# A change to a kernel

A Trainium2 kernel in raw Bass. Each change is traced through the code before it is run; then its result is given, and at the end why.

## The inputs

From the reference program:

~~~python
kernel_name = 'mk_adj_resnorm_d4_adj_64_d46c98'
~~~

The reference program's inputs, by name, type and shape:

~~~text
x: float32 [3327, 64]
adj: float32 [3327, 3327]
L0_gnn_W: float32 [64, 128]
L1_gnn_weight: float32 [64, 64]
L1_gnn_bias: float32 [64]
L2_gnn_W: float32 [128, 64]
L2_gnn_b: float32 [64]
L3_gnn_weight: float32 [64, 64]
L3_gnn_bias: float32 [64]
~~~

## The kernel

This version passes the check below. Parts that the changes do not touch are left out, as marked.

~~~python
import concourse.bass as bass
from concourse import mybir
from contextlib import ExitStack
import numpy as np
P = 128
N = 3327
NT = (N + P - 1) // P
NPAD = NT * P
C = 64
CA = C + 1
CW = 4
W = CW * P
CHUNKS = [(t, min(CW, NT - t)) for t in range(0, NT, CW)]
NC = len(CHUNKS)
NQ = NT // 2
# ... lines 16 to 29 left out
(OFF_ID, OFF_TRI, OFF_W0, OFF_W2) = (i * P for i in range(4))
(OFF_B1, OFF_B2, OFF_B3, OFF_W1, OFF_W3, OFF_MID, OFF_HINV, OFF_SPREAD) = (4 * P + i * C for i in range(8))
OFF_ROWS = OFF_SPREAD + P
OFF_SIGN = OFF_ROWS + P
NPAR = OFF_SIGN + 2
KF = C + 32
KR = KF + 2
GROUPS = [(0, 1, 6), (2, 3), (4, 5)]
POSTED = [c for g in GROUPS for c in g]
SHORT = GROUPS[0][2]
POST0 = {0: NT, 1: NT + 9, SHORT: NT + 18, 2: 2 * NT, 3: 2 * NT + NQ}
LATE = GROUPS[2]
READY = len(POST0)
RING = 8
MK = 5
# ... lines 45 to 69 left out
for J in range(CHUNKS[-1][0], NT):
    WIDEN_AT[J] = max(WIDEN_AT[J], POST2[-1] + POSTC2)
def adj_resnorm_program(nc, adjT, xin, xTin, params, out):
# ... lines 73 to 75 left out
    PAIRS = [(A, J, min(nt, J - I0 + 2) * P, min(nt, J - I0)) for A, (I0, nt) in enumerate(CHUNKS) for J in range(I0, NT, 2)]
# ... lines 77 to 93 left out
    LOADS = [("g", g, J) for g in range(len(GROUPS)) for J in reversed(range(NT))]
    NS = len(LOADS)
# ... lines 96 to 102 left out
    for n, (kind, k, _) in enumerate(LOADS):
# ... lines 104 to 111 left out
    with ctx:
        def sb(name, shape, dt=f32):
            return ctx.enter_context(nc.sbuf_tensor(name, shape, dt))
        def sem(name):
            return ctx.enter_context(nc.semaphore(name))
        par = sb("par", [P, NPAR])
        XA = sb("XA", [P, NT, CA])
        XB = sb("XB", [P, NT, CA])
        w8 = sb("w8", [P, NT, NPAD], u8)
# ... lines 121 to 125 left out
        pb = sb("pb", [P, 2 * CW * C + CW * KR + CW * C])
        WX = sb("WX", [P, P])
        flagX = sb("flagX", [P, 2, W], bf16)
        tri = sb("tri", [P, P], bf16)
# ... lines 130 to 132 left out
        small = sb("small", [P, 16, NT])
        cst = sb("cst", [P, 2])
        one = cst[:, 1:2]
        PS = ctx.enter_context(nc.psum_tensor("PS", [P, 8, W], f32))
        ident = par[:, OFF_ID:OFF_ID + P]
        b_all = lambda off, nt: par[:, off:off + C].unsqueeze(1).to_broadcast([P, nt, C])
        deg, dcl, rdeg0, rdeg2, x2, Bv, coef, Bc, n2, nrm, mean, var, std, rstd, Av, gap = (
            small[:, i, :] for i in range(16))
        sdot = rdeg0
        place = lambda J: (slice(J % 2 * C, (J % 2 + 1) * C), slice(J // 2 * P, (J // 2 + 1) * P))
# ... lines 143 to 151 left out
        ws = CHUNKS[SHORT][1] * P
        mask_short = [extra[:, ws + i * P:ws + (i + 1) * P].bitcast(bf16) for i in range(MK)]
        sum_short = extra[:, 0:ws]
        short = lambda n: mirror[:, n % RING * ws:(n % RING + 1) * ws]
        sums = [scratch[:, i:i + 2, :].rearrange("p a w -> p (a w)") for i in (MK, MK + 2)]
        WB = NT * P // 2
        wide = [scratch[:, :, :].rearrange("p a w -> p (a w)")[:, i * WB:(i + 1) * WB].bitcast(i16) for i in range(WR)]
        widebf = [scratch[:, :, :].rearrange("p a w -> p (a w)")[:, i * WB:(i + 1) * WB].bitcast(bf16) for i in range(WR)]
        outT = ring[:, 0:2, :].rearrange("p a w -> p (a w)").rearrange("p (b w) -> p b w", w=W)
        odd = mirror[0:C, NPAD - W:NPAD]
# ... lines 162 to 165 left out
        z2 = pb[:, 2 * CW * C + CW * KR:].rearrange("p (t c) -> p t c", c=C)
        dev = pb[:, 2 * CW * C:3 * CW * C].rearrange("p (t c) -> p t c", c=C)
        zv = scratch[:, 16, :].rearrange("p (t a c) -> p t a c", a=2, c=C)
        spread = par[:, OFF_ROWS:OFF_ROWS + P]
        s_par, s_x, s_xTin, s_out = sem("s_par"), sem("s_x"), sem("s_xTin"), sem("s_out")
        s_ld = [sem(f"s_ld{i}") for i in range(RING)]
# ... lines 172 to 179 stand in the diff
            sem("q_" + n) for n in ("cosh", "u", "v", "flag", "lv", "sinh", "r", "y", "L", "h", "hT", "kd", "kt", "agg"))
        s_mc, s_scaled, s_go1, s_fl, s_wp, s_wc, s_pool = (
            sem("q_" + n) for n in ("mc", "scaled", "go1", "fl", "wp", "wc", "pool"))
        s_pacc, s_prow, s_ev, s_p1, s_t1, s_avx, s_pz, s_sq, s_pn, s_pe, s_fac, s_ry, s_mean, s_dev, s_pvar, s_rs, s_xr = (
            sem("p_" + n) for n in ("acc", "row", "ev", "p1", "t1", "avx", "z", "sq", "n2", "exp", "fac", "ry", "mean", "dev",
                                    "var", "rs", "xr"))
        s_n2, s_nrm, s_x1 = (sem("t_" + n) for n in ("n2", "nrm", "x1"))
        s_wdv, s_wac, s_l3, s_oTd, s_oTa, s_out3, s_y3, s_v3, s_sd3, s_o3 = (
            sem("t_" + n) for n in ("wdv", "wac", "l3", "oTd", "oTa", "out", "y", "var", "std", "o"))
        s_odd, s_mid, s_rs3, s_yc3 = (sem("t_" + n) for n in ("odd", "mid", "rs", "yc"))
        block = ctx.enter_context(nc.Block())
        def bc(ap, nt, c=C):
            return ap.unsqueeze(2).to_broadcast([P, nt, c])
        ACC = {0: 0, 2: 4}
        slot = lambda n: ring[:, n % RING, :]
        WACT = [J for J in range(NT) if J % 3 == 2]
        WDVE = [J for J in range(NT) if J % 3 != 2]
# ... lines 197 to 200 left out
        def within(c):
            return slice(c % 2 * W, c % 2 * W + CHUNKS[c][1] * P)
        def nth(st, c):
            return POSTED.index(c) if st == 0 else c
        count_bank = lambda c: 4 if c == SHORT else 2 + c % 2
        group_of = lambda c: min(g for g in range(len(GROUPS)) if c in GROUPS[g])
        @block.sync
        def _(sp):
            sp.dma_start(XA[:, :, 0:C], xin).then_inc(s_x, 16)
            sp.dma_start(par[:, :], params).then_inc(s_par, 16)
            for n, (kind, k, q) in enumerate(LOADS):
                if n == RING:
                    sp.dma_start(stack0[C:2 * C, 0:NPAD], xTin).then_inc(s_xTin, 16)
                m = n - RING
                if m >= 0:
                    mk, mi, mq = LOADS[m]
                    if mk == "p":
                        sp.wait_ge(s_kd, mi + 1)
                    elif mk == "m":
                        if MIRRORS[mi] > 0:
                            sp.wait_ge(s_kt, MIRRORS[mi])
# ... lines 222 to 227 stand in the diff
                            sp.wait_ge(S_[2]["grp"], m - L2_BASE + 1)
                if kind == "g":
                    I0 = CHUNKS[GROUPS[k][0]][0]
                    sp.dma_start(slot(n), adjT[q * P:(q + 1) * P, I0 * P:I0 * P + 2 * W]).then_inc(s_ld[n % RING], 16)
                    if SHORT in GROUPS[k]:
                        I0 = CHUNKS[SHORT][0]
                        sp.dma_start(short(n), adjT[q * P:(q + 1) * P, I0 * P:I0 * P + ws]).then_inc(s_ls[n % RING], 16)
                elif kind == "c":
                    I0, nt = CHUNKS[k]
                    J0 = NT - 2 - 2 * q
                    dst = slot(n).rearrange("p (j w) -> p j w", j=2)[:, :, 0:nt * P]
                    src = adjT[J0 * P:(J0 + 2) * P, I0 * P:(I0 + nt) * P].rearrange("(j p) w -> p j w", p=P)
                    sp.dma_start(dst, src).then_inc(s_ld[n % RING], 16)
                elif kind == "p":
                    A, J, w, _ = PAIRS[k]
                    I0 = CHUNKS[A][0]
                    dst = slot(n).rearrange("p (j w) -> p j w", j=2)[:, :, 0:w]
                    src = adjT[J * P:(J + 2) * P, I0 * P:I0 * P + w].rearrange("(j p) w -> p j w", p=P)
                    sp.dma_start(dst, src).then_inc(s_ld[n % RING], 16)
                else:
                    A, J, _, nm = PAIRS[k]
                    I0 = CHUNKS[A][0]
                    if nm:
                        dst = slot(n)[:, 0:nm * 2 * P].rearrange("p (b f) -> p b f", f=2 * P)
                        src = adjT[I0 * P:(I0 + nm) * P, J * P:(J + 2) * P].rearrange("(b p) f -> p b f", p=P)
                        sp.dma_start(dst, src).then_inc(s_ld[n % RING], 16)
            for g, (I0, nt) in enumerate(G3):
                sp.wait_ge(s_o3, g + 1)
                sp.dma_start(out[:, I0:I0 + nt, :], XA[:, I0:I0 + nt, 0:C]).then_inc(s_out, 16)
            sp.wait_ge(s_out, 16 * len(G3))
        def arrived(eng, n):
            eng.wait_ge(s_ld[n % RING], ARRIVE[n])
        def short_arrived(eng, n):
            eng.wait_ge(s_ls[n % RING], 16 * (n // RING + 1))
        @block.gpsimd
        def _(pool):
# ... lines 264 to 268 left out
            def link(ins):
                chain[0] += 1
                ins.then_inc(s_pool, 1)
                pool.wait_ge(s_pool, chain[0])
            def dot(A):
# ... lines 274 to 278 left out
                g.tensor_tensor(sq[:, 0:nt, 0:C - 1], zv[:, 0:nt, 0, 0:C - 1], XB[:, I0:I0 + nt, 1:C], ALU.mult).then_inc(s_p1, 1)
                t1 = yb[:, 0:nt, :]
                link(g.tensor_tensor(t1, zv[:, 0:nt, 1, :], bc(Bc[:, I0:I0 + nt], nt), ALU.mult))
                g.tensor_tensor(t1, t1, b_all(OFF_B1, nt), ALU.add).then_inc(s_t1, 1)
            def total(A):
# ... lines 284 to 288 left out
                g.tensor_tensor(y, z2[:, 0:nt, :], yb[:, 0:nt, :], ALU.add).then_inc(s_pz, 1)
                pool.wait_ge(s_pz, A + 1)
                g.tensor_tensor(sq[:, 0:nt, :], y, y, ALU.mult).then_inc(s_sq, 1)
            def residual(A):
# ... lines 293 to 296 left out
                g.tensor_tensor(y, y, XB[:, I0:I0 + nt, 0:C], ALU.add).then_inc(s_ry, 1)
# ... lines 298 to 302 left out
                if A > 0:
                    pool.wait_ge(s_pvar, A)
                g.tensor_tensor(dev[:, 0:nt, :], y, y, ALU.mult).then_inc(s_dev, 1)
            def normalise(A):
                I0, nt = CHUNKS[A]
# ... lines 308 to 313 stand in the diff
                    dot(A)
                for A in due(SUM_STEP, s):
                    total(A)
                for A in due(EXP_STEP, s):
                    residual(A)
# ... lines 319 to 323 left out
                if 0 <= p < NP_:
                    w = PAIRS[p][2]
                    pool.wait_ge(s_h, p + 1)
                    arrived(pool, L1_BASE + 2 * p)
# ... lines 328 to 331 left out
                    g.tensor_tensor(kdb[p % 2][:, :, 0:w], yl[p % 3][:, :, 0:w],
                                    slot(L1_BASE + 2 * p).rearrange("p (j w) -> p j w", j=2)[:, :, 0:w],
                                    ALU.mult).then_inc(s_kd, 1)
            for c, (I0, nt) in enumerate(CHUNKS):
                y = XA[:, I0:I0 + nt, 0:C]
                pool.wait_ge(s_rs3, c + 1)
                nc.gpsimd.tensor_tensor(y, y, bc(rstd[:, I0:I0 + nt], nt), ALU.mult).then_inc(s_o3, 1)
        @block.vector
        def _(dve):
            chain = [0]
            def link(ins):
                chain[0] += 1
                ins.then_inc(s_dve, 1)
                dve.wait_ge(s_dve, chain[0])
            v = nc.vector
            def centre(y, lo, hi):
                link(v.reduce_sum(mean[:, lo:hi], y, AX))
                link(v.tensor_scalar(mean[:, lo:hi], mean[:, lo:hi], 1.0 / C, None, ALU.mult))
                return v.tensor_tensor(y, y, bc(mean[:, lo:hi], hi - lo), ALU.subtract)
            def refine(lo, hi):
                ve, r, t = std[:, lo:hi], rstd[:, lo:hi], mean[:, lo:hi]
                link(v.tensor_scalar(ve, var[:, lo:hi], 1.0 / C, LN_EPS, ALU.mult, ALU.add))
                link(v.tensor_tensor(t, r, r, ALU.mult))
                link(v.tensor_tensor(t, t, ve, ALU.mult))
                link(v.tensor_scalar(t, t, -0.5, 1.5, ALU.mult, ALU.add))
                link(v.tensor_tensor(r, r, t, ALU.mult))
            def norm_last(y, dst, lo, hi, refined=False):
                if refined:
                    refine(lo, hi)
                else:
                    link(v.reciprocal(rstd[:, lo:hi], std[:, lo:hi]))
                return v.tensor_tensor(dst, y, bc(rstd[:, lo:hi], hi - lo), ALU.mult)
            def post_b(st, c):
                I0, nt = CHUNKS[c]
                hi = I0 + nt
                q = S_[st]
                X = XA[:, I0:hi, 0:C]
                y, s = yb[:, 0:nt, :], sq[:, 0:nt, :]
                z = PS[:, 6, 0:nt * 2 * C].rearrange("p (t a c) -> p t a c", a=2, c=C)
                dve.wait_ge(q["z"], nth(st, c) + 1)
                if st == 0:
                    if c != LATE[1]:
                        hd = I0 + 2 * CW if c == LATE[0] else hi
                        link(v.tensor_copy(deg[:, I0:hd], PS[:, 7, 0:hd - I0]))
                    link(v.tensor_scalar(rdeg0[:, I0:hi], deg[:, I0:hi], 1.0, None, ALU.add))
                    link(v.tensor_scalar(rdeg2[:, I0:hi], rdeg0[:, I0:hi], 1.0, None, ALU.max))
# ... lines 378 to 385 stand in the diff
                    link(v.tensor_tensor(y, y, b_all(OFF_B2, nt), ALU.add))
                    link(v.tensor_scalar(y, y, 0.0, None, ALU.max))
                    link(v.tensor_tensor(s, y, y, ALU.mult))
                    v.reduce_sum(n2[:, I0:hi], s, AX).then_inc(s_n2, 1)
                    dve.wait_ge(s_nrm, c + 1)
                    link(v.tensor_scalar(nrm[:, I0:hi], nrm[:, I0:hi], 1e-12, None, ALU.max))
# ... lines 392 to 398 stand in the diff
                if c == 0:
                    dve.wait_ge(s_xT2c, NC)
                v.tensor_tensor(gramM[0:C, I0 * P:(I0 + nt) * P], PS[0:C, ACC[2] + c % 2, 0:nt * P], odd[:, 0:nt * P],
                                ALU.add).then_inc(S_[2]["accT"], 1)
            def post_c(st, c):
                I0, nt = CHUNKS[c]
                hi = I0 + nt
                q = S_[st]
# ... lines 407 to 413 stand in the diff
                x = XB[:, I0:hi, 0:C]
                last = XB[:, I0:hi, C - 1:C].to_broadcast([P, nt, C - 1])
                link(v.scalar_tensor_tensor(dst[:, 0:nt, 0:C - 1], last, -1.0 / 9.0, x[:, :, 0:C - 1], ALU.mult, ALU.add))
            def gram_features(c):
# ... lines 418 to 424 stand in the diff
                link(v.reciprocal(g, t))
                if nth(0, c) > 0:
                    dve.wait_ge(S_[0]["xT"], nth(0, c))
                dst = rf
                hyperbolic(dst, c)
                v.scalar_tensor_tensor(dst[:, 0:nt, 0:C - 1], dst[:, 0:nt, 0:C - 1], -2.0, bc(g, nt, C - 1), ALU.mult, ALU.mult)
                dve.wait_ge(S_[0]["new"], nth(0, c) + 1)
                v.tensor_tensor(dst[:, 0:nt, C - 1:C], XB[:, I0:hi, C:CA], g.unsqueeze(2), ALU.mult)
                v.tensor_scalar(dst[:, 0:nt, C + 1:KR:KF - C], bc(B, nt, 2), 0.0, 0.5, ALU.is_lt,
                                ALU.subtract).then_inc(S_[0]["fac"], 1)
            def support(c):
# ... lines 436 to 446 left out
                X = XB[:, I0:I0 + nt, 0:C]
                link(v.tensor_tensor(X, X, b_all(OFF_B3, nt), ALU.add))
                centre(X, I0, I0 + nt).then_inc(s_y3, 1)
# ... lines 450 to 452 left out
            v.tensor_copy(tri[:, :], par[:, OFF_TRI:OFF_TRI + P])
            v.tensor_scalar(rest[:, :], par[:, OFF_TRI:OFF_TRI + P], -1.0, -1.0, ALU.mult, ALU.add).then_inc(s_cst, 1)
            def moving(A):
# ... lines 456 to 458 left out
                for h in range(2):
                    rows, _ = place(I0 + h)
                    src = gramM[rows, I0 // 2 * P:(I0 + nt) // 2 * P].rearrange("p (t f) -> p t f", f=P)
                    for d in range(2):
                        dst = gramX[d * C:(d + 1) * C, A % 2, 0:nt * P].rearrange("p (t f) -> p t f", f=P)[:, h:nt:2, :]
                        v.tensor_scalar(dst, src, par[rows, OFF_SIGN:OFF_SIGN + 1], None, ALU.mult)
                v.tensor_scalar(flagX[C:KR, A % 2, 0:nt * P], flagM[:, I0 * P:(I0 + nt) * P],
                                par[C:KR, OFF_SIGN + 1:OFF_SIGN + 2], None, ALU.mult).then_inc(s_mc, 1)
            def hooks(n):
                for c in POST0:
                    if n - POST0[c] == 6:
# ... lines 470 to 476 stand in the diff
                    return
                chunks = GROUPS[LOADS[n][1]]
                if n >= MK:
                    dve.wait_ge(s_cnt, COUNTED[(n - MK + 1, GROUPS[LOADS[n - MK + 1][1]][-1])])
                if SHORT in chunks:
                    short_arrived(dve, n)
                    v.tensor_scalar(mask_short[n % MK], short(n), 0.0, None, ALU.not_equal)
                arrived(dve, n)
                v.tensor_scalar(maskb[n % MK], slot(n), 0.0, None, ALU.not_equal).then_inc(s_mask, 1)
            mask(0)
            for n, (_, g, J) in enumerate(LOADS[0:NS]):
                mask(n + 1)
# ... lines 489 to 504 stand in the diff
                    dve.wait_ge(s_cnt, COUNTED[(NT - 1, SHORT)])
                    dve.wait_ge(S_[0]["xTc"], 1)
                    moving(0)
            def coefficients():
                dve.wait_ge(S_[0]["new"], NC)
# ... lines 510 to 517 left out
            def flush(f):
# ... lines 519 to 528 left out
                else:
                    v.tensor_tensor(dst, src, dst, ALU.add).then_inc(s_fl, 1)
            def row_factor(A):
# ... lines 532 to 536 left out
                link(v.scalar_tensor_tensor(Av[:, lo:hi].unsqueeze(2), sdot[:, lo:hi].unsqueeze(2), -2.0, U, ALU.mult, ALU.add))
# ... lines 538 to 544 left out
            def tangent_factor(A):
# ... lines 546 to 551 left out
                v.tensor_tensor(Av[:, lo:hi], std[:, lo:hi], rstd[:, lo:hi], ALU.mult).then_inc(s_fac, 1)
# ... lines 553 to 558 left out
            def row_variance(A):
                lo, nt = CHUNKS[A]
                dve.wait_ge(s_dev, A + 1)
                v.reduce_sum(var[:, lo:lo + nt], dev[:, 0:nt, :], AX).then_inc(s_pvar, 1)
            def scaled(lo, hi):
                v.tensor_tensor(XA[:, lo:hi, 0:C], XB[:, lo:hi, 1:CA], bc(gap[:, lo:hi], hi - lo), ALU.mult).then_inc(s_scaled, 1)
            dve.wait_ge(S_[0]["grp"], NS)
            v.memset(mirror[C:2 * C, 0:2 * P], 0.0)
            scaled(0, CHUNKS[LATE[0]][0])
            for s in range(-1, END):
                p = s - 2
                if 0 <= p < NP_ and PAIRS[p][3]:
# ... lines 571 to 573 left out
                    arrived(dve, L1_BASE + 2 * p + 1)
                    if p > 0:
                        dve.wait_ge(s_agg, p)
                    v.tensor_tensor(tiles(ktb), tiles(PS[:, 6:8, :]),
                                    slot(L1_BASE + 2 * p + 1)[:, 0:2 * wm].rearrange("p (b j f) -> p j b f", j=2, f=P),
# ... lines 579 to 589 left out
                p = s
                if 0 <= p < NP_:
                    w = PAIRS[p][2]
                    y = yl[p % 3][:, :, 0:w]
                    dve.wait_ge(s_sinh, p + 1)
                    dve.wait_ge(s_flag, p + 1)
# ... lines 596 to 601 stand in the diff
                    u = ub[p % 2][:, :, 0:w]
                    dve.wait_ge(s_u, p + 1)
                    v.scalar_tensor_tensor(u, cosh(p, w), 1.0, u, ALU.add, ALU.mult).then_inc(s_v, 1)
# ... lines 605 to 618 stand in the diff
                        moving(A)
                for A in due(DOT_STEP, s):
                    row_factor(A)
                for A in due(SUM_STEP, s):
                    norm_square(A)
                for A in due(NORM_STEP, s):
# ... lines 625 to 629 left out
            def widen(J):
                if J >= WR:
                    dve.wait_ge(s_l3, DECAYED[(J - WR, NB - 1)])
                v.tensor_scalar(wide[J % WR], w8[:, J, :], float(P), None, ALU.mult).then_inc(s_wdv, 1)
# ... lines 634 to 636 left out
            for g in range(END2 + SPLIT2):
                for c in after2(ACCT2, g):
                    sum_halves(c)
                for c in after2(POSTB2, g):
                    post_b(2, c)
# ... lines 642 to 648 left out
            dve.wait_ge(s_l3, DECAYED[(NT - 1, 1)])
            v.tensor_copy(outT[:, 1, :], PS[:, 1, :]).then_inc(s_oTd, 1)
            dve.wait_ge(s_l3, DECAYED[(NT - 1, 3)])
            v.tensor_copy(outT[0:C, 3, 0:CHUNKS[-1][1] * P], PS[0:C, 3, 0:CHUNKS[-1][1] * P]).then_inc(s_oTd, 1)
            dve.wait_ge(s_y3, NC)
            def spread(c):
                I0, nt = CHUNKS[c]
                dve.wait_ge(s_v3, c + 1)
                v.reduce_sum(var[:, I0:I0 + nt], sq3(c), AX).then_inc(s_mid, 1)
            def scale(c):
                I0, nt = CHUNKS[c]
                dve.wait_ge(s_sd3, c + 1)
                v.reciprocal(rstd[:, I0:I0 + nt], std[:, I0:I0 + nt]).then_inc(s_rs3, 1)
            for c in range(NC + 2):
                if c < NC:
                    I0, nt = CHUNKS[c]
                    dve.wait_ge(s_out3, c + 1)
                    v.tensor_tensor(XA[:, I0:I0 + nt, 0:C], final(c).rearrange("p (t c) -> p t c", c=C),
                                    XB[:, I0:I0 + nt, 0:C], ALU.add).then_inc(s_yc3, 1)
# ... lines 668 to 672 left out
        def _(act):
            a = nc.scalar
            def copy_accT(st, c):
                nt = CHUNKS[c][1]
                if st == 0:
                    act.wait_ge(S_[0]["grp"], (group_of(c) + 1) * NT)
                    I0 = CHUNKS[c][0]
                    if c == SHORT:
                        a.copy(stack0[0:C, I0 * P:(I0 + 1) * P], PS[0:C, 5, 0:P])
                        a.copy(stack0[0:C, (I0 + 1) * P:(I0 + 2) * P], PS[C:2 * C, 5, 0:P]).then_inc(S_[0]["accT"], 1)
                        return
                    a.copy(stack0[0:C, I0 * P:(I0 + nt) * P],
                           PS[c % 2 * C:(c % 2 + 1) * C, ACC[0] + group_of(c) % 2, 0:nt * P]).then_inc(S_[0]["accT"], 1)
                else:
# ... lines 687 to 689 left out
                    a.copy(odd[:, 0:nt * P], PS[C:2 * C, ACC[2] + c % 2, 0:nt * P]).then_inc(s_odd, 1)
            def deviation(lo, hi, ready, n, done):
                act.wait_ge(ready, n)
                a.activation(std[:, lo:hi], var[:, lo:hi], ACT.Sqrt, bias=cst[:, 0:1], scale=1.0 / C).then_inc(done, 1)
            act_chain = [0]
            def link(ins):
                act_chain[0] += 1
                ins.then_inc(s_act, 1)
                act.wait_ge(s_act, act_chain[0])
            def squares(y, dst, lo, hi, done=None):
                for i in range(hi - lo):
                    last = a.activation(sq[:, i, :], y[:, i, :], ACT.Square, accum_out=dst[:, lo + i:lo + i + 1])
                if done is None:
                    link(last)
                else:
                    last.then_inc(done, 1)
            def norm_std(st, c):
# ... lines 707 to 710 left out
                act.wait_ge(S_[st]["var"], nth(st, c) + 1)
                squares(yb, var, I0, I0 + nt)
                if st == 0 and c in LATE:
                    link(a.activation(std[:, I0:I0 + nt], var[:, I0:I0 + nt], ACT.Ln, bias=cst[:, 0:1], scale=1.0 / C))
                    a.activation(rstd[:, I0:I0 + nt], std[:, I0:I0 + nt], ACT.Exp, scale=-0.5).then_inc(S_[0]["std"], 1)
                else:
# ... lines 717 to 729 stand in the diff
                if st == 0:
                    tiles = PS[0:C, 7, 0:nt * P].rearrange("p (t f) -> p t f", f=P)
                    for h in range(2):
                        rows, _ = place(I0 + h)
                        n = len(range(h, nt, 2))
                        dst = gramM[rows, I0 // 2 * P:(I0 // 2 + n) * P].rearrange("p (t f) -> p t f", f=P)
                        a.copy(dst, tiles[:, h:nt:2, :])
                    a.copy(flagM[:, I0 * P:(I0 + nt) * P], PS[C:KR, 7, 0:nt * P]).then_inc(S_[0]["xTc"], 1)
                else:
                    a.copy(gramM[0:C, I0 * P:(I0 + nt) * P], PS[0:C, 7, 0:nt * P]).then_inc(S_[2]["xTc"], 1)
            def hooks(n):
                for g in (0, 1):
                    if n == (g + 1) * NT:
                        for c in GROUPS[g]:
                            copy_accT(0, c)
# ... lines 745 to 758 stand in the diff
                    I0, nt = CHUNKS[c]
                    act.wait_ge(s_cnt, COUNTED[(n, c)])
                    a.activation(w8[:, J, I0 * P:(I0 + nt) * P], PS[:, count_bank(c), 0:nt * P], ACT.Relu).then_inc(s_w8, 1)
                hooks(n)
            for c in LATE:
                copy_accT(0, c)
            def acc_copy(A):
                lo, nt = CHUNKS[A]
                act.wait_ge(s_agg, LAST[A] + 1)
                a.copy(mirror[0:C, lo * P:(lo + nt) * P], PS[0:C, A % 2, 0:nt * P]).then_inc(s_pacc, 1)
            def rows_copy(A):
# ... lines 770 to 774 left out
                a.copy(z2[:, 0:nt, :], PS[:, 7, 0:nt * C].rearrange("p (t c) -> p t c", c=C))
                a.copy(scratch[:, 16, 0:nt * P], PS[:, 6, 0:nt * P]).then_inc(s_ev, 1)
            def exps(A):
# ... lines 778 to 780 left out
                link(a.activation(var[:, lo:hi], n2[:, lo:hi], ACT.Ln))
                a.activation(rstd[:, lo:hi], var[:, lo:hi], ACT.Exp, scale=-0.5)
                link(a.activation(nrm[:, lo:hi], var[:, lo:hi], ACT.Exp, scale=0.5))
                a.activation(std[:, lo:hi], nrm[:, lo:hi], ACT.Exp, scale=-2.0).then_inc(s_pe, 1)
            def inverse_deviation(A):
# ... lines 786 to 788 left out
                link(a.activation(std[:, lo:hi], var[:, lo:hi], ACT.Ln, bias=cst[:, 0:1], scale=1.0 / C))
                a.activation(rstd[:, lo:hi], std[:, lo:hi], ACT.Exp, scale=-0.5).then_inc(s_rs, 1)
            for s in range(-1, END):
                p = s
                if 0 <= p < NP_:
# ... lines 794 to 796 left out
                    a.activation(u, u, ACT.Ln, bias=SINH_FLOOR, scale=2.0 ** -SINH_SHIFT).then_inc(s_lv, 1)
# ... lines 798 to 804 left out
                    a.activation(y, u, ACT.Exp, bias=LOG_SHIFT, scale=0.5).then_inc(s_sinh, 1)
                if s == 1:
                    norm_std(0, LATE[1])
                    copy_xT(0, LATE[0])
# ... lines 809 to 811 left out
                if 0 <= p < NP_:
# ... lines 813 to 816 left out
                    a.activation(ub[p % 2][:, :, 0:w], cosh(p, w), ACT.Relu, bias=-1.0).then_inc(s_u, 1)
                p = s
                if 0 <= p < NP_:
                    w = PAIRS[p][2]
                    u, y = ub[p % 2][:, :, 0:w], yl[p % 3][:, :, 0:w]
                    act.wait_ge(s_sinh, p + 1)
# ... lines 823 to 830 stand in the diff
                    exps(A)
                for A in due(STD_STEP, s):
                    inverse_deviation(A)
                p = s
                if 0 <= p < NP_:
                    w = PAIRS[p][2]
# ... lines 837 to 844 stand in the diff
                if J >= WR:
                    act.wait_ge(s_l3, DECAYED[(J - WR, NB - 1)])
                a.activation(wide[J % WR], w8[:, J, :], ACT.Copy, scale=float(P)).then_inc(s_wac, 1)
            act.wait_ge(s_xr, NC)
            for J in WACT:
                if J < WR:
                    widen(J)
            for c in range(NC):
                I0, nt = CHUNKS[c]
                act.wait_ge(s_xT2, c + 1)
                a.copy(gramM[C:2 * C, I0 * P:(I0 + nt) * P], PS[0:C, 7, 0:nt * P]).then_inc(s_xT2c, 1)
# ... lines 856 to 865 left out
            act.wait_ge(s_l3, DECAYED[(NT - 1, 0)])
            a.copy(outT[:, 0, :], PS[:, 0, :]).then_inc(s_oTa, 1)
            act.wait_ge(s_l3, DECAYED[(NT - 1, 2)])
            a.copy(outT[:, 2, :], PS[:, 2, :]).then_inc(s_oTa, 1)
            for c, (I0, nt) in enumerate(CHUNKS):
# ... lines 871 to 874 left out
            deviation(CHUNKS[-1][0], NT, s_mid, NC, s_sd3)
        @block.tensor
        def _(pe):
            T = nc.tensor
            def project(st, c):
                I0, nt = CHUNKS[c]
                off = OFF_W0 if st == 0 else OFF_W2
                pe.wait_ge(S_[st]["accT"], nth(st, c) + 1)
                if st == 0:
                    pe.wait_ge(s_xTin, 16)
                    if nth(0, c) > 0 and c != LATE[1]:
                        pe.wait_ge(S_[0]["xTc"], nth(0, c))
                    pe.wait_ge(s_wc, 1)
                else:
                    pe.wait_ge(s_xT2c, c + 1)
                if nth(st, c) > 0:
                    pe.wait_ge(S_[st]["var"], nth(st, c))
                for i in range(nt):
                    cols = slice((I0 + i) * P, (I0 + i + 1) * P)
                    both = stack0[:, cols] if st == 0 else gramM[:, cols]
# ... lines 895 to 900 stand in the diff
                        last = T.matmul(PS[:, 7, i:i + 1], total[:, at + i * P:at + (i + 1) * P], one, start=True, stop=True)
                last.then_inc(S_[st]["z"], 1)
            def x_transposes(st, c):
                I0, nt = CHUNKS[c]
                pe.wait_ge(S_[st]["new" if st == 0 else "feat"], nth(st, c) + 1)
                if st == 0:
                    pe.wait_ge(S_[0]["fac"], nth(0, c) + 1)
                if nth(st, c) > 0:
                    pe.wait_ge(S_[st]["xTc"], nth(st, c))
                if st == 2 and c > 0:
                    pe.wait_ge(s_x1, c)
                for i in range(nt):
                    src = rf[:, i, :] if st == 0 else XB[:, I0 + i, 0:C]
                    rows = KR if st == 0 else C
                    last = T.transpose(PS[0:rows, 7, i * P:(i + 1) * P], src, ident)
                last.then_inc(S_[st]["xT"], 1)
            def supports(c):
# ... lines 918 to 921 left out
                for i in range(nt):
                    t = I0 + i
                    last = T.matmul(PS[:, 7, i * C:(i + 1) * C], gramM[0:C, t * P:(t + 1) * P],
                                    par[0:C, OFF_W3:OFF_W3 + C], start=True, stop=True)
                last.then_inc(S_[2]["sup"], 1)
            def hooks(n):
                for c in POST0:
                    if n - POST0[c] == 4:
                        project(0, c)
                    if n - POST0[c] == 10:
                        x_transposes(0, c)
            def products(n, c, first, last, tiles):
                w = CHUNKS[c][1] * P
                arrived(pe, n)
# ... lines 936 to 938 left out
                for half, (J, jj) in enumerate(tiles):
                    ins = T.matmul(PS[half * C:(half + 1) * C, ACC[2] + c % 2, 0:w], XA[:, J, 0:C],
                                   slot(n)[:, jj * W:jj * W + w], start=first, stop=last, skip_group_check=True)
                ins.then_inc(S_[2]["grp"], 1)
            def count(n, c, first):
                w = CHUNKS[c][1] * P
                mask = lambda m: mask_short[m % MK] if c == SHORT else maskb[m % MK][:, within(c)]
                bank = PS[:, count_bank(c), 0:w]
                if not first:
                    pe.wait_ge(s_w8, COUNTED[(n - 1, c)])
                    T.matmul(bank, rest[:, :], mask(n - 1), start=False, stop=False, skip_group_check=True)
                T.matmul(bank, tri[:, :], mask(n), start=first, stop=True, skip_group_check=True).then_inc(s_cnt, 1)
            def stage0():
                for n, (_, g, J) in enumerate(LOADS[0:NS]):
                    first, last = J == NT - 1, J == 0
                    pe.wait_ge(s_mask, n + 1)
                    if first and g > 0:
                        pe.wait_ge(s_w8, len([step for step in COUNTS if step[0] < n]))
                    for c in GROUPS[g]:
                        count(n, c, first)
                    if first and g >= 2:
                        pe.wait_ge(S_[0]["accT"], nth(0, GROUPS[g - 2][1]) + 1)
# ... lines 961 to 970 left out
            def decay(J, b):
# ... lines 972 to 976 left out
                for part in range(SPLIT):
                    for h in range(2):
                        if 2 * b + h < NC:
                            I0, nt = CHUNKS[2 * b + h]
                            last = T.matmul(PS[h * C:(h + 1) * C, b, 0:nt * P], s3[:, J, part, :],
                                            widebf[J % WR][:, I0 * P:(I0 + nt) * P], start=(J == 0 and part == 0),
                                            stop=(J == NT - 1 and part == SPLIT - 1), skip_group_check=True)
                last.then_inc(s_l3, 1)
# ... lines 985 to 1008 left out
            def own_transposes(c):
                I0, nt = CHUNKS[c]
                if c > 0:
                    pe.wait_ge(s_xT2c, c)
                for i in range(nt):
                    last = T.transpose(PS[0:C, 7, i * P:(i + 1) * P], XA[:, I0 + i, 0:C], ident)
                last.then_inc(s_xT2, 1)
            pe.wait_ge(s_par, 16)
            pe.wait_ge(s_x, 16)
            pe.wait_ge(s_cst, 2)
# ... lines 1019 to 1025 stand in the diff
                if n == 0:
                    pe.wait_ge(S_[0]["xTc"], NC)
                    pe.wait_ge(S_[0]["var"], NC)
                if n >= 1:
                    kind, i = BOTH[n - 1]
                    if kind == "r":
# ... lines 1032 to 1034 left out
            def distances(p):
                A, J, w, _ = PAIRS[p]
# ... lines 1037 to 1039 left out
                for j in range(2):
                    rows, cols = place(J + j)
                    last = T.matmul(cosh(p, w)[:, j, :], gramM[rows, cols], gramX[rows, A % 2, 0:w],
                                    start=True, stop=False, skip_group_check=True)
                last.then_inc(s_cosh, 1)
            def flags(p):
                A, J, w, _ = PAIRS[p]
                pe.wait_ge(s_v, p + 1)
                for j in range(2):
                    rows = slice(C + 32 * j, C + 32 * j + 2)
                    last = T.matmul(cosh(p, w)[:, j, :], flagM[32 * j:32 * j + 2, (J + j) * P:(J + j + 1) * P], flagX[rows, A % 2, 0:w],
                                    start=False, stop=True, skip_group_check=True)
                last.then_inc(s_flag, 1)
            def rows_of(A):
# ... lines 1054 to 1057 left out
                for i in range(nt):
                    both = mirror[:, (lo + i) * P:(lo + i + 1) * P]
                    T.matmul(PS[:, 6, i * P:(i + 1) * P], both, spread, start=True, stop=True)
                for i in range(0, nt, 2):
                    last = T.matmul(PS[:, 7, i * C:(i + 2) * C], gramM[:, (lo + i) // 2 * P:((lo + i) // 2 + 1) * P],
                                    WX[:, :], start=True, stop=True)
                last.then_inc(s_prow, 1)
            pe.wait_ge(S_[0]["xTc"], READY)
            pe.wait_ge(s_w8, len(COUNTS))
            for s in range(-1, END):
# ... lines 1068 to 1081 left out
                if 0 <= p < NP_:
# ... lines 1083 to 1097 left out
                    for j in range(2):
                        for i in range(w // P):
                            last = T.matmul(PS[0:C, A % 2, i * P:(i + 1) * P], XA[:, J + j, 0:C],
                                            kdb[p % 2][:, j, i * P:(i + 1) * P], start=(p == FIRST[A] and j == 0 and i == 0),
                                            stop=(p == LAST[A] and j == 1), skip_group_check=True)
                            if i < nm:
                                last = T.matmul(PS[C:2 * C, f % 2, ((J + j) % CW) * P:((J + j) % CW + 1) * P], XA[:, I0 + i, 0:C],
                                                ktb[:, j, i * P:(i + 1) * P], start=(J == FLUSH[f][1] and j == 0 and i == 0),
                                                stop=(i == nm - 1), skip_group_check=True)
                    last.then_inc(s_agg, 1)
# ... lines 1108 to 1110 left out
                if 0 <= p < NP_:
                    nm = PAIRS[p][3]
                    if nm:
                        pe.wait_ge(s_h, p + 1)
                        release(("h", p))
                        for j in range(2):
                            for i in range(nm):
                                last = T.transpose(PS[:, 6 + j, i * P:(i + 1) * P], yl[p % 3][:, j, i * P:(i + 1) * P], ident)
                        last.then_inc(s_hT, 1)
# ... lines 1120 to 1123 left out
            pe.wait_ge(S_[2]["var"], NC)
            pe.wait_ge(s_x1, NC)
            for c, (I0, nt) in enumerate(CHUNKS):
# ... lines 1127 to 1131 left out
                rows = slice(h * C, (h + 1) * C)
                for i in range(nt):
                    last = T.matmul(final(c)[:, i * C:(i + 1) * C], outT[rows, b, i * P:(i + 1) * P], par[rows, OFF_MID:OFF_MID + C],
                                    start=True, stop=True)
                last.then_inc(s_out3, 1)
_INPUTS = ("adjT", "xin", "xT", "params")
def kernel(x, adj, L0_gnn_W, L1_gnn_weight, L1_gnn_bias, L2_gnn_W, L2_gnn_b, L3_gnn_weight, L3_gnn_bias):
# ... lines 1139 to 1141 left out
    adjT = np.ascontiguousarray(np.pad(np.asarray(adj).T, ((0, pad), (0, pad))))
    xin = np.ascontiguousarray(np.pad(np.asarray(x), ((0, pad), (0, 0))).reshape(NT, P, C).transpose(1, 0, 2))
    tri = (100.0 * np.eye(P) - np.tril(np.ones((P, P)), -1)).astype(np.float32)
    rows = lambda b: np.broadcast_to(np.asarray(b), (P, C))
    tall = lambda w: np.pad(np.asarray(w), ((0, P - C), (0, 0)))
    twice = lambda w: np.concatenate([w, w])
    W0, W2 = np.asarray(L0_gnn_W).T, np.asarray(L2_gnn_W)
    none = np.zeros((C, C), np.float32)
    mid = (np.eye(C) - np.ones((C, C)) / C).astype(np.float32)
    hinv = np.concatenate([np.eye(C - 1) - 1.0 / 72.0, np.full((1, C - 1), -1.0 / 8.0)])
    hinv = np.pad(hinv, ((0, 0), (0, 1))).astype(np.float32)
    spread = np.eye(C, C, 1)
    spread[0:C - 1, 0] = -1.0
    spread = spread.astype(np.float32)
    sums = np.eye(C, dtype=np.float32)
    sums[0:C - 1, 0:C - 1] += 1.0
    sign = np.full((P, 2), -1.0, np.float32)
    sign[C - 1::C, 0] = 1.0
# ... lines 1160 to 1166 stand in the diff
    xT = np.ascontiguousarray(np.pad(np.asarray(x), ((0, pad), (0, 0))).T)
    arrays = {"adjT": adjT, "xin": xin, "xT": xT, "params": params}
    nc = bacc.Bacc("TRN2", target_bir_lowering=False, num_devices=1)
    args = [nc.dram_tensor(n, arrays[n].shape, mybir.dt.float32, kind="ExternalInput").ap() for n in _INPUTS]
    out = nc.dram_tensor("out", (P, NT, C), mybir.dt.float32, kind="ExternalOutput").ap()
    adj_resnorm_program(nc, *args, out)
    r = run_bass_kernel_spmd(nc, [arrays], core_ids=[0])
    y = np.asarray(r.results[0]["out"])
    return np.ascontiguousarray(y.transpose(1, 0, 2).reshape(NPAD, C)[:N])
~~~

## The check

Each version is built for the chip and then run in the instruction-level simulator with its race detector on. The run must end, and the outputs must be finite and agree with the reference within bounds. A version can fail by a data race, a semaphore race, a deadlock, NaN or inf, wrong values, a read of memory that it has not written, or a refusal by the build. The simulator fills memory that was never written with NaN and refuses most reads of bytes that still belong to an earlier tile. The race detector takes semaphore waits and drains, with what follows from them, as order. Queue order serves between TensorE's matmuls and transposes, except in the row-tile case below; on another engine it does not order a compute instruction's write after an earlier compute instruction's read, whatever the distance. It also counts as data races, when nothing orders them, two engines on one PSUM bank and 32-partition quadrant, reads included; two matmuls from different row tiles of one tiling mode into one bank and quadrant; and two Pool instructions in which different Q7 cores both read or both write the same 16 partitions, the cores being counted from each operand's start partition. A wait on an engine's compute instruction covers its earlier compute instructions. Most reads of SBUF or PSUM bytes last written under another tensor's name are refused, padding included.

## Change 1, to the kernel above

~~~diff
--- before.py
+++ after.py
@@ -172,8 +172,8 @@
         s_ls = [sem(f"s_ls{i}") for i in range(RING)]
         s_cst = sem("s_cst")
         s_dve, s_act = sem("s_dve"), sem("s_act")
-        s_mask, s_w8, s_cnt, s_sum, s_xT2, s_xT2c = (
-            sem("s_" + n) for n in ("mask", "w8", "cnt", "sum", "xT2", "xT2c"))
+        s_mask, s_w8, s_cnt, s_sum, s_psum, s_xT2, s_xT2c = (
+            sem("s_" + n) for n in ("mask", "w8", "cnt", "sum", "psum", "xT2", "xT2c"))
         S_ = {st: {n: sem(f"{n}{st}") for n in ("grp", "accT", "z", "var", "std", "feat", "x2", "fac", "new", "xT", "xTc",
                                                  "sup")} for st in (0, 2)}
         s_cosh, s_u, s_v, s_flag, s_lv, s_sinh, s_r, s_y, s_L, s_h, s_hT, s_kd, s_kt, s_agg = (
@@ -222,6 +222,7 @@
                     elif m < L1_BASE:
                         sp.wait_ge(s_mask, m + 1)
                         sp.wait_ge(s_sum, m + 1)
+                        sp.wait_ge(s_psum, m + 1)
                         sp.wait_ge(S_[0]["grp"], m + 1)
                     else:
                         if m - L2_BASE + 1 > 0:
@@ -308,6 +309,21 @@
                 y = XA[:, I0:I0 + nt, 0:C]
                 pool.wait_ge(s_rs, A + 1)
                 g.tensor_tensor(y, y, bc(rstd[:, I0:I0 + nt], nt), ALU.mult).then_inc(s_xr, 1)
+            for n, (_, k, J) in enumerate(LOADS[0:NS]):
+                if SHORT in GROUPS[k]:
+                    short_arrived(pool, n)
+                    acc, tile = sum_short, short(n)
+                else:
+                    arrived(pool, n)
+                    acc, tile = sums[k % 2][:, 2 * W - ws:2 * W], slot(n)[:, 2 * W - ws:2 * W]
+                if n > 0:
+                    pool.wait_ge(s_psum, n)
+                if J == NT - 1:
+                    if k >= 2:
+                        pool.wait_ge(S_[0]["z"], nth(0, GROUPS[k - 2][1]) + 1)
+                    g.tensor_copy(acc, tile).then_inc(s_psum, 1)
+                else:
+                    g.tensor_tensor(acc, acc, tile, ALU.add).then_inc(s_psum, 1)
             pool.wait_ge(s_par, 16)
             for s in range(-1, END):
                 for A in due(DOT_STEP, s):
@@ -378,8 +394,7 @@
                     link(v.reciprocal(rdeg0[:, I0:hi], rdeg0[:, I0:hi]))
                     link(v.reciprocal(rdeg2[:, I0:hi], rdeg2[:, I0:hi]))
                     link(v.tensor_tensor(y, z[:, :, 0, :], bc(rdeg0[:, I0:hi], nt), ALU.mult))
-                    link(v.tensor_tensor(y, z[:, :, 1, :], y, ALU.add))
-                    link(v.tensor_tensor(y, y, X, ALU.add))
+                    v.tensor_tensor(y, z[:, :, 1, :], y, ALU.add).then_inc(q["var"], 1)
                 else:
                     link(v.tensor_tensor(y, z[:, :, 0, :], bc(rdeg2[:, I0:hi], nt), ALU.mult))
                     link(v.tensor_tensor(y, z[:, :, 1, :], y, ALU.add))
@@ -392,7 +407,7 @@
                     link(v.reciprocal(nrm[:, I0:hi], nrm[:, I0:hi]))
                     link(v.tensor_tensor(y, y, bc(nrm[:, I0:hi], nt), ALU.mult))
                     link(v.tensor_tensor(y, y, X, ALU.add))
-                centre(y, I0, hi).then_inc(q["var"], 1)
+                    centre(y, I0, hi).then_inc(q["var"], 1)
             def sum_halves(c):
                 I0, nt = CHUNKS[c]
                 dve.wait_ge(s_odd, c + 1)
@@ -407,7 +422,13 @@
                 y, s = yb[:, 0:nt, :], sq[:, 0:nt, :]
                 new = XB[:, I0:hi, 0:C]
                 dve.wait_ge(q["std"], nth(st, c) + 1)
-                norm_last(y, new, I0, hi, st == 0 and c in LATE).then_inc(q["feat"], 1)
+                last = norm_last(y, new, I0, hi, st == 0 and c in LATE)
+                if st == 2:
+                    last.then_inc(q["feat"], 1)
+                else:
+                    link(v.tensor_tensor(x2[:, I0:hi], rstd[:, I0:hi], rstd[:, I0:hi], ALU.mult))
+                    link(v.tensor_tensor(x2[:, I0:hi], x2[:, I0:hi], var[:, I0:hi], ALU.mult))
+                    v.tensor_scalar(XB[:, I0:hi, C:CA], x2[:, I0:hi].unsqueeze(2), 1.0, None, ALU.add).then_inc(q["new"], 1)
             def hyperbolic(dst, c):
                 I0, nt = CHUNKS[c]
                 hi = I0 + nt
@@ -418,7 +439,6 @@
                 I0, nt = CHUNKS[c]
                 hi = I0 + nt
                 B, g, t = Bv[:, I0:hi], gap[:, I0:hi], Av[:, I0:hi]
-                dve.wait_ge(S_[0]["x2"], nth(0, c) + 1)
                 link(v.tensor_scalar(B, x2[:, I0:hi], -1.0, 1.0, ALU.mult, ALU.add))
                 link(v.scalar_tensor_tensor(t.unsqueeze(2), B.unsqueeze(2), -1.0, B.unsqueeze(2), ALU.mult, ALU.max))
                 link(v.tensor_scalar(t, t, MIN_GAP, None, ALU.max))
@@ -470,7 +490,6 @@
                         post_b(0, c)
                     if n - POST0[c] == 8:
                         post_c(0, c)
-                    if n - POST0[c] == 10:
                         gram_features(c)
             def mask(n):
                 if n >= NS:
@@ -489,16 +508,14 @@
                 total = sums[g % 2]
                 if n > 0:
                     dve.wait_ge(s_sum, n)
+                w = 2 * W if SHORT in GROUPS[g] else 2 * W - ws
+                total, tile = total[:, 0:w], slot(n)[:, 0:w]
                 if J == NT - 1:
                     if g >= 2:
                         dve.wait_ge(S_[0]["z"], nth(0, GROUPS[g - 2][1]) + 1)
-                    if SHORT in GROUPS[g]:
-                        v.tensor_copy(sum_short, short(n))
-                    v.tensor_copy(total, slot(n)).then_inc(s_sum, 1)
-                else:
-                    if SHORT in GROUPS[g]:
-                        v.tensor_tensor(sum_short, sum_short, short(n), ALU.add)
-                    v.tensor_tensor(total, total, slot(n), ALU.add).then_inc(s_sum, 1)
+                    v.tensor_copy(total, tile).then_inc(s_sum, 1)
+                else:
+                    v.tensor_tensor(total, total, tile, ALU.add).then_inc(s_sum, 1)
                 hooks(n)
                 if n == POST0[3]:
                     dve.wait_ge(S_[0]["z"], nth(0, SHORT) + 1)
@@ -596,6 +613,7 @@
                     v.scalar_tensor_tensor(y, cosh(p, w), 1.0, y, ALU.max, ALU.add).then_inc(s_y, 1)
                 if s == 1:
                     post_c(0, LATE[1])
+                    gram_features(LATE[1])
                 p = s + 1
                 if 0 <= p < NP_:
                     w = PAIRS[p][2]
@@ -605,14 +623,12 @@
                 if s == -1:
                     post_b(0, LATE[0])
                 if s == 0:
+                    post_b(0, LATE[1])
                     post_c(0, LATE[0])
-                    post_b(0, LATE[1])
                     gram_features(LATE[0])
-                if s == 1:
-                    gram_features(LATE[1])
-                if s == 4:
+                if s == 7:
                     scaled(CHUNKS[LATE[0]][0], NT)
-                if s == 5:
+                if s == 12:
                     coefficients()
                 for A in range(1, NC):
                     if MOVE_AT[A] == s:
@@ -717,13 +733,6 @@
                     deviation(I0, I0 + nt, S_[st]["var"], nth(st, c) + 1, S_[st]["std"])
                 if st == 0 and nth(0, c) == READY - 1:
                     a.preload_act_table_set(LOOP_FUNCTIONS)
-            def features(c):
-                I0, nt = CHUNKS[c]
-                hi = I0 + nt
-                act.wait_ge(S_[0]["feat"], nth(0, c) + 1)
-                squares(XB[:, I0:hi, 0:C], x2, I0, hi, S_[0]["x2"])
-                act.wait_ge(S_[0]["x2"], nth(0, c) + 1)
-                a.activation(XB[:, I0:hi, C:CA], x2[:, I0:hi].unsqueeze(2), ACT.Identity, bias=1.0).then_inc(S_[0]["new"], 1)
             def copy_xT(st, c):
                 I0, nt = CHUNKS[c]
                 act.wait_ge(S_[st]["xT"], nth(st, c) + 1)
@@ -745,14 +754,14 @@
                 for c in POST0:
                     if n - POST0[c] == 7:
                         norm_std(0, c)
-                    if n - POST0[c] == 9:
-                        features(c)
                     if n - POST0[c] == 11:
                         copy_xT(0, c)
             act.wait_ge(s_cst, 2)
             act.wait_ge(s_wp, 1)
             a.copy(spread[:, C:2 * C], PS[:, 6, 0:C])
             a.copy(WX[0:C, 0:C], PS[0:C, 6, C:2 * C])
+            a.copy(par[0:C, OFF_W0:OFF_W0 + C], PS[0:C, 7, 0:C])
+            a.copy(par[C:2 * C, OFF_W0 + C:OFF_W0 + 2 * C], PS[C:2 * C, 7, C:2 * C])
             a.copy(WX[C:2 * C, C:2 * C], PS[C:2 * C, 6, 2 * C:3 * C]).then_inc(s_wc, 1)
             for n, (_, g, J) in enumerate(LOADS[0:NS]):
                 for c in GROUPS[g]:
@@ -823,8 +832,6 @@
                     a.activation(u, u, ACT.Exp, bias=-LOG_SHIFT, scale=-0.5).then_inc(s_r, 1)
                 if s == 0:
                     norm_std(0, LATE[0])
-                if s == 1:
-                    features(LATE[1])
                 for A in due(ROWS_STEP, s):
                     rows_copy(A)
                 for A in due(NORM_STEP, s):
@@ -837,8 +844,6 @@
                     y = yl[p % 3][:, :, 0:w]
                     act.wait_ge(s_y, p + 1)
                     a.activation(y, y, ACT.Ln).then_inc(s_L, 1)
-                if s == 0:
-                    features(LATE[0])
                 if s == 1:
                     copy_xT(0, LATE[1])
             def widen(J):
@@ -895,6 +900,7 @@
                     last = T.matmul(PS[:, 6, i * 2 * C:(i + 1) * 2 * C], both, par[:, off:off + 2 * C], start=True, stop=True)
                 if st == 0:
                     pe.wait_ge(s_sum, (group_of(c) + 1) * NT)
+                    pe.wait_ge(s_psum, (group_of(c) + 1) * NT)
                     total = sum_short if c == SHORT else sums[group_of(c) % 2]
                     at = 0 if c == SHORT or c in LATE else within(c).start
                     for i in range(2 * CW if c == LATE[0] else 0 if c == LATE[1] else nt):
@@ -1019,7 +1025,13 @@
             T.matmul(PS[:, 6, 0:C], par[0:C, OFF_SPREAD:OFF_SPREAD + P], par[0:C, OFF_W1:OFF_W1 + C], start=True, stop=True)
             T.matmul(PS[0:C, 6, C:2 * C], par[0:C, OFF_HINV:OFF_HINV + C], par[0:C, OFF_W1:OFF_W1 + C], start=True, stop=True)
             T.matmul(PS[C:2 * C, 6, 2 * C:3 * C], par[0:C, OFF_HINV:OFF_HINV + C], par[0:C, OFF_W1:OFF_W1 + C],
-                     start=True, stop=True).then_inc(s_wp, 1)
+                     start=True, stop=True)
+            low, high = slice(0, C), slice(C, 2 * C)
+            T.matmul(PS[low, 7, 0:C], par[low, OFF_W0:OFF_W0 + C], par[low, OFF_MID:OFF_MID + C], start=True, stop=True)
+            T.matmul(PS[high, 7, C:2 * C], par[high, OFF_W0 + C:OFF_W0 + 2 * C], par[high, OFF_MID:OFF_MID + C],
+                     start=True, stop=False, skip_group_check=True)
+            T.matmul(PS[high, 7, C:2 * C], ident[high, high], par[high, OFF_MID:OFF_MID + C], start=False, stop=True,
+                     skip_group_check=True).then_inc(s_wp, 1)
             stage0()
             def release(use):
                 n = BOTH.index(use)
@@ -1160,7 +1172,7 @@
     sign[C:KR:KF - C, 1] = APART / 2
     sign[C + 1:KR:KF - C, 1] = -2 * APART
     params = np.ascontiguousarray(np.concatenate(
-        [np.eye(P, dtype=np.float32), tri, np.block([[W0[C:], none], [none, W0[:C]]]),
+        [np.eye(P, dtype=np.float32), tri, np.block([[W0[C:].T, none], [none, W0[:C].T]]),
          np.block([[W2[C:], none], [W2[C:], W2[:C]]]),
          rows(L1_gnn_bias), rows(L2_gnn_b), rows(L3_gnn_bias), tall(L1_gnn_weight), tall(L3_gnn_weight), twice(mid),
          tall(hinv), tall(twice(spread).T), twice(sums), np.zeros((P, C)), sign], axis=1).astype(np.float32))
~~~

### Trace

1. Hunks, in order.
 - New semaphore `s_psum`.
 - SP also waits `s_psum` before refilling a layer-0 slot.
 - Pool gains a loop over LOADS[0:NS]; it sums `short(n)` into `sum_short`, or the tail of `slot(n)` into the tail of `sums[k % 2]`.
 - `post_b`, st 0: adding X and `centre` go; `var` is incremented at the second product. `centre` moves under the else.
 - `post_c`, st 0: DVE computes x2 and the last XB column and increments `new`.
 - `gram_features` drops the `x2` wait.
 - The DVE hook runs `gram_features` at +8.
 - The DVE summing narrows its width.
 - The pair loop: `gram_features(LATE[1])` moves; at s == 0 `post_b(0, LATE[1])` moves above `post_c(0, LATE[0])`; `scaled` and `coefficients` move later.
 - ACT loses `features` and gains two copies from bank 7 into `par`.
 - PE `project` waits `s_psum`; PE adds three matmuls into bank 7; the W0 blocks in params are transposed.

2. Constants. N = 3327 gives NT = 26. CHUNKS has seven entries: 0 to 5 with nt = 4 and chunk 6 with nt = 2, starting at tile 24. So SHORT = 6, LATE = (4, 5), ws = 256, W = 512, READY = 5, and nth(0, 4) = 5, nth(0, 5) = 6.

3. Pool sums. For k = 0, Pool writes `sum_short` while DVE writes all 1024 columns of `sums[0]`. For k = 1 and 2, DVE writes columns 0:768 and Pool 768:1024, which are disjoint. At n = 0 `tensor_copy` initialises; at n = 1 the wait for 1 orders the read of `acc`; at n = 77 the wait is 77. At n = 52 (k = 2) Pool takes over the tail of `sums[0]`, which DVE wrote in k = 0. Is that ordered? `pool.wait_ge(S_[0]["z"], nth(0, 1) + 1)` waits for 2, and project(0, 1) itself waited `s_sum` 26. DVE's tail writes and PE's reads both precede. All operands are SBUF, so Pool may touch them.

4. Slot release. SP waits `s_mask`, `s_sum`, `s_psum` and `grp` at m + 1, covering Pool's new reads of `slot(n)` and `short(n)`. `project` waits both sums at 26, 52 or 78 before reading. Pool's waits depend on loads and `z`, while project's `s_psum` requirement concerns its own group, so no cycle shows.

5. The folded weights. `par[low, OFF_W0...]` now holds W0[C:].T as the stationary operand, so the product is W0[C:] @ mid. The high half gives W0[:C] @ mid, then `ident[high, high]` adds mid with start=False. mid is stored twice, so partitions 64 to 127 hold it. stack0's upper half is xT, so z[:, :, 1, :] is the centred x W + x, and z[:, :, 0, :] the centred neighbour part. A per-row factor keeps it centred, so dropping `centre` and X is sound algebra.
 Bank 7's low and high outputs come from different row tiles, but lie in quadrants 0–1 and 2–3. The Trainium skill's PSUM page says groups in different quadrants of one bank are independent. The second high matmul finds its bits set and adds. ACT reads after `s_wp`; the last copy carries `s_wc`, which `project` awaits before touching banks 6 and 7 or these weights.

6. The `new` path. x2 = rstd² · var, with var the raw sum of squares from `squares`, so it equals the squared norm. `norm_last` links its writes of rstd, and the linked x2 instruction after it covers the unlinked XB write, since a wait covers earlier instructions. `gram_features` then reads x2 and XB in order, and later awaits `new` before XB's last column. For chunk 0: `post_b` at +6, `norm_std` at +7, `post_c` and the features at +8, transposes at +10.

7. The s == 0 reorder. Both functions use one buffer: `y, s = yb[:, 0:nt, :], sq[:, 0:nt, :]`. Before the change, `post_c(0, 4)` consumed yb and only then `post_b(0, 5)` refilled it. Now DVE issues `post_b(0, 4)` at s = -1, then at s = 0 `post_b(0, 5)`, then `post_c(0, 4)`. Does anything hold back `post_b(0, 5)` until ACT's `squares(yb, var, ...)` of chunk 4 is done?
 - `post_b(0, 5)` waits only `z` >= 7. Its producer, project(0, 5), waits `var` >= 6, a DVE increment by `post_b(0, 4)`, which says nothing of ACT's reads. It skips `xTc` because c == LATE[1].
 - The `std` wait that used to order this, 6 in `post_c(0, 4)`, now comes after the overwrite.

8. Could waits of the pair loop supply the order? ACT runs `norm_std(0, LATE[0])` at s = 0, after that trip's `s_sinh`, `s_u` and `s_r` instructions. DVE's printed waits before `post_b(0, 5)` are `s_sinh` 1, `s_flag` 1 and `s_u` 2, all for ACT work issued ahead of `norm_std`; `s_flag` comes from PE after `s_v`, a DVE result. Part of the PE loop (lines 1068 to 1081), where project(0, 5) is called, is left out. The printed waits give no order, so ACT's four Square reads of yb and DVE's writes of yb for chunk 5 are free to overlap.

9. Suppose the timing were kind and ACT finished first. `post_c(0, 4)` still takes `norm_last(y, new, 16, 20, True)` from yb, which now holds chunk 5's rows. The 512 nodes of chunk 4 would get chunk 5's vectors scaled by chunk 4's rstd. `yb` has no parity index in either function or in `norm_std`, so a second buffer cannot save it. Wrong values are therefore certain on every schedule.

10. Deadlock there? `norm_std(0, 4)` needs `var` 6, given at s = -1, and `post_c(0, 4)` then finds `std` 6. Nothing circular appears. The later moves of `scaled` and `coefficients` do not touch yb.

11. Weighing. Steps 3 to 6 close. Step 7 leaves an unordered write of yb by DVE against reads by ACT, met in the pair loop at s = 0; step 9 makes the result wrong as well. The race detector would meet the race during the run, before any output is compared. The forecast is a data race on yb, with wrong values behind it.

Verdict before the run: it fails with a data race (chance of passing: 3 in 100).

### Result

The version failed with a data race.

~~~text
RaceCondition: Single-core race (core 0)
WRITE(pb) without proper synchronization with prior op READ(pb) which is Activation instruction #239, but this WRITE is only synchronized with Activation instructions through #237.
Prior Instruction I-3944 : ACT Activation wait:S[var0]>=6 out=[dt.float32@pb_set+256:[[1160, 128], [1, 64]], dt.float32@small_set+302:[[416, 128], [1, 1]]] in=[dt.float32@pb_set:[[1160, 128], [1, 64]], 0, 1, 0] func=ActivationFunctionType.Square 
Current Instruction I-2144 : DVE TensorTensor wait:S[s_dve]>=80 out=[dt.float32@pb_set:[[1160, 128], [1, 256]]] in=[dt.float32@PS_set+3072:[[4096, 128], [128, 4], [1, 64]], dt.float32@small_set+72:[[416, 128], [1, 4], [0, 64]]] op=AluOpType.mult  update:S[s_dve]++1
~~~

## Trying a fix

Step 7 found it: I-3944 is the ACT Square of `norm_std(0, LATE[0])` behind `var0` 6, and I-2144 the `rdeg0` product of `post_b(0, LATE[1])` on `yb` in `pb`. The repair must put `post_c`'s `std` wait and its `yb` read before that product.

~~~diff
--- before.py
+++ after.py
@@ -624,6 +624,6 @@
                     post_b(0, LATE[0])
                 if s == 0:
+                    post_c(0, LATE[0])
                     post_b(0, LATE[1])
-                    post_c(0, LATE[0])
                     gram_features(LATE[0])
                 if s == 7:
~~~

`post_c(0, LATE[0])` now waits for `std` 6, which follows ACT's four Square reads, and consumes `yb` before chunk 5 refills it; its linked x2 product covers that read. ACT reaches `norm_std(0, LATE[0])` after `var` 6, given at s == -1, so the earlier wait closes no cycle. The remaining risk is a fault hidden so far: the later `scaled` and `coefficients`, whose waiters are partly left out, or the folded weights. These look sound as printed. Chance of passing: 85 in 100.

The patched version passed the check.

The run confirms that restoring the old order of the two calls was enough for the check: the race is gone, the outputs agree, and no later fault appeared in the simulator (the patched version was not run on a chip). The patch cures the fault. It takes back part of one hunk, the issue of `post_b(0, LATE[1])` ahead of the `std` wait. The rest of the change passed together, so no other part is proven alone.

## Why change 1 failed

The rule comes from the check: a write must be ordered after another engine's earlier read of the same bytes, and only semaphore waits and drains, with what follows from them, give that order. Before the change, `dve.wait_ge(q["std"], nth(st, c) + 1)` inside `post_c` supplied that order, since ACT raises `std` only after `link` has covered the squares. A chip would be harmed too (not run): program order alone gives wrong rows, and the Trainium skill's overview calls unsynced access by parallel engines a real hazard.

The trace in hindsight. The forecast was right, and step 7 decided it: the message confirms the very pair it named. One detail is wrong, without effect on the forecast: step 1 puts the `var` increment at "the second product", but that line is an addition, `v.tensor_tensor(y, z[:, :, 1, :], y, ALU.add)`. Step 8 admitted that the place where PE calls project(0, 5) is left out; the message's "only synchronized with Activation instructions through #237" settles that no hidden wait helped. Step 9's second fault, chunk 5's rows normalised as chunk 4, follows from the printed order but was not run to a comparison; the patched version does not have it. Its passing run also bears out steps 3 to 6 in the simulator: Pool sums, folded weights and the DVE `new` path.

To carry over. When two calls that share a single-slot scratch buffer are swapped, list the waits inside the call that moved later, and check whether one of them was all that kept the other call's writes behind another engine's reads. Check too whether the moved call still reads its own data from that buffer.
